# Rescheduling phase boundaries in the fused attention and MoE kernel: startup loads, first FFN transposes, slot lists, routed-unit DMA order and the final residual adds

A Trainium2 kernel in raw Bass for eight cores, reviewed for correctness before it was run.

## The reference

~~~python
import numpy as np
import jax
import jax.numpy as jnp
def _softmax(x, axis=-1):
    return jax.nn.softmax(x, axis=axis)
def _gelu(x):
    return jax.nn.gelu(x, approximate=True)
def _silu(x):
    return jax.nn.silu(x)
def _sigmoid(x):
    return jax.nn.sigmoid(x)
def _layernorm(x, axis=-1, eps=1e-5):
    m = jnp.mean(x, axis=axis, keepdims=True)
    v = jnp.var(x, axis=axis, keepdims=True)
    return (x - m) / jnp.sqrt(v + eps)
def _scatter_add(tgt, idx, src, axis=0):
    return tgt.at[idx].add(src)
def _segment_sum(src, seg, n):
    return jax.ops.segment_sum(src, seg, n)
kernel_name = 'mk_sandwich_d1_jaxref_1024_4b3356'
def setup_inputs(seed: int = 0):
    np.random.seed(seed)
    _w = jnp.asarray
    def _L0_attn_setup():
        import jax, jax.numpy as jnp
        import numpy as np
        B, S, D = (4, 2048, 1024)
        key = jax.random.key(seed)
        ks = jax.random.split(key, 7)
        s = 1.0 / np.sqrt(D)
        return {'x': jax.random.normal(ks[0], (B, S, D), dtype=jnp.float32), 'Wq': jax.random.normal(ks[1], (D, D), dtype=jnp.float32) * s, 'bq': jnp.zeros((D,), dtype=jnp.float32), 'Wk': jax.random.normal(ks[2], (D, D), dtype=jnp.float32) * s, 'bk': jnp.zeros((D,), dtype=jnp.float32), 'Wv': jax.random.normal(ks[3], (D, D), dtype=jnp.float32) * s, 'bv': jnp.zeros((D,), dtype=jnp.float32)}
    _L0_attn_in = _L0_attn_setup()
    def _L0_ffn_setup():
        import jax, jax.numpy as jnp
        import numpy as np
        from jax import lax
        DIM = 1024
        N_EXPERTS = 16
        TOPK = 4
        N_GROUPS = 4
        TOPK_GROUPS = 2
        ROUTE_SCALE = 1.0
        INTER = 512
        SHARED_INTER = 2 * INTER
        def _gate(x, gate_w):
            T = x.shape[0]
            logits = x @ gate_w.T
            scores = jax.nn.softmax(logits.astype(jnp.float32), axis=-1)
            original_scores = scores
            g = scores.reshape(T, N_GROUPS, N_EXPERTS // N_GROUPS)
            group_scores = g.max(axis=-1)
            _, gidx = lax.top_k(group_scores, TOPK_GROUPS)
            gmask = jnp.zeros_like(group_scores).at[jnp.arange(T)[:, None], gidx].set(1.0)
            masked = (g * gmask[..., None]).reshape(T, N_EXPERTS)
            _, indices = lax.top_k(masked, TOPK)
            weights = jnp.take_along_axis(original_scores, indices, axis=1)
            weights = weights * ROUTE_SCALE
            return (weights.astype(x.dtype), indices)
        key = jax.random.key(seed)
        ks = jax.random.split(key, 8)
        s = lambda fan_in: 1.0 / np.sqrt(fan_in)
        return {'x': jax.random.normal(ks[0], (2, 1024, DIM), dtype=jnp.float32), 'gate_w': jax.random.normal(ks[1], (N_EXPERTS, DIM), dtype=jnp.float32) * s(DIM), 'w1': jax.random.normal(ks[2], (N_EXPERTS, DIM, INTER), dtype=jnp.float32) * s(DIM), 'w2': jax.random.normal(ks[3], (N_EXPERTS, INTER, DIM), dtype=jnp.float32) * s(INTER), 'w3': jax.random.normal(ks[4], (N_EXPERTS, DIM, INTER), dtype=jnp.float32) * s(DIM), 'ws1': jax.random.normal(ks[5], (DIM, SHARED_INTER), dtype=jnp.float32) * s(DIM), 'ws2': jax.random.normal(ks[6], (SHARED_INTER, DIM), dtype=jnp.float32) * s(SHARED_INTER), 'ws3': jax.random.normal(ks[7], (DIM, SHARED_INTER), dtype=jnp.float32) * s(DIM)}
    _L0_ffn_in = _L0_ffn_setup()
    _d = {
        "L0_attn_x": _L0_attn_in["x"],
        "L0_attn_Wq": _L0_attn_in["Wq"],
        "L0_attn_bq": _L0_attn_in["bq"],
        "L0_attn_Wk": _L0_attn_in["Wk"],
        "L0_attn_bk": _L0_attn_in["bk"],
        "L0_attn_Wv": _L0_attn_in["Wv"],
        "L0_attn_bv": _L0_attn_in["bv"],
        "L0_ffn_gate_w": _L0_ffn_in["gate_w"],
        "L0_ffn_w1": _L0_ffn_in["w1"],
        "L0_ffn_w2": _L0_ffn_in["w2"],
        "L0_ffn_w3": _L0_ffn_in["w3"],
        "L0_ffn_ws1": _L0_ffn_in["ws1"],
        "L0_ffn_ws2": _L0_ffn_in["ws2"],
        "L0_ffn_ws3": _L0_ffn_in["ws3"],
    }
    _x0 = _d["L0_attn_x"]
    _d["L0_attn_x"] = jax.random.normal(jax.random.fold_in(jax.random.key(seed), 1), (16, 2048, 1024), dtype=_x0.dtype)
    del _x0
    return _d
def reference(L0_attn_x, L0_attn_Wq, L0_attn_bq, L0_attn_Wk, L0_attn_bk, L0_attn_Wv, L0_attn_bv, L0_ffn_gate_w, L0_ffn_w1, L0_ffn_w2, L0_ffn_w3, L0_ffn_ws1, L0_ffn_ws2, L0_ffn_ws3):
    def _L0_attn_ref(x, Wq, bq, Wk, bk, Wv, bv):
        import jax, jax.numpy as jnp
        import numpy as np
        B, S, D = (4, 2048, 1024)
        q = jnp.einsum('bsd,ed->bse', x, Wq) + bq
        k = jnp.einsum('bsd,ed->bse', x, Wk) + bk
        v = jnp.einsum('bsd,ed->bse', x, Wv) + bv
        d_k = k.shape[-1]
        scores = jnp.einsum('bqd,bkd->bqk', q, k) / jnp.sqrt(jnp.float32(d_k))
        weights = jax.nn.softmax(scores, axis=-1)
        out = jnp.einsum('bqk,bqd->bkd', weights, v)
        return out
    def _L0_ffn_ref(x, gate_w, w1, w2, w3, ws1, ws2, ws3):
        import jax, jax.numpy as jnp
        import numpy as np
        from jax import lax
        DIM = 1024
        N_EXPERTS = 16
        TOPK = 4
        N_GROUPS = 4
        TOPK_GROUPS = 2
        ROUTE_SCALE = 1.0
        INTER = 512
        SHARED_INTER = 2 * INTER
        def _gate(x, gate_w):
            T = x.shape[0]
            logits = x @ gate_w.T
            scores = jax.nn.softmax(logits.astype(jnp.float32), axis=-1)
            original_scores = scores
            g = scores.reshape(T, N_GROUPS, N_EXPERTS // N_GROUPS)
            group_scores = g.max(axis=-1)
            _, gidx = lax.top_k(group_scores, TOPK_GROUPS)
            gmask = jnp.zeros_like(group_scores).at[jnp.arange(T)[:, None], gidx].set(1.0)
            masked = (g * gmask[..., None]).reshape(T, N_EXPERTS)
            _, indices = lax.top_k(masked, TOPK)
            weights = jnp.take_along_axis(original_scores, indices, axis=1)
            weights = weights * ROUTE_SCALE
            return (weights.astype(x.dtype), indices)
        shape = x.shape
        xt = x.reshape(-1, DIM)
        T = xt.shape[0]
        weights, indices = _gate(xt, gate_w)
        c = jnp.zeros((T, N_EXPERTS), dtype=xt.dtype)
        c = c.at[jnp.arange(T)[:, None], indices].add(weights)
        h1 = jnp.einsum('td,edi->tei', xt, w1)
        h3 = jnp.einsum('td,edi->tei', xt, w3)
        a = jax.nn.silu(h1) * h3
        y = jnp.einsum('tei,eid,te->td', a, w2, c)
        z = jax.nn.silu(xt @ ws1) * (xt @ ws3) @ ws2
        return (y + z).reshape(shape)
    x = L0_attn_x
    x = x + _layernorm(_L0_attn_ref(_layernorm(x, axis=-1), L0_attn_Wq, L0_attn_bq, L0_attn_Wk, L0_attn_bk, L0_attn_Wv, L0_attn_bv), axis=-1)
    x = x + _layernorm(_L0_ffn_ref(_layernorm(x, axis=-1), L0_ffn_gate_w, L0_ffn_w1, L0_ffn_w2, L0_ffn_w3, L0_ffn_ws1, L0_ffn_ws2, L0_ffn_ws3), axis=-1)
    return x
~~~

## The kernel before

This version passed the check below.

Parts that the change does not touch are left out, as marked.

~~~python
import numpy as np
import contextlib
import itertools
import concourse.bass as bass
import concourse.mybir as mybir
from concourse.bass_utils import run_bass_kernel_spmd
F32 = mybir.dt.float32
BF16 = mybir.dt.bfloat16
I32 = mybir.dt.int32
U32 = mybir.dt.uint32
AF = mybir.ActivationFunctionType
ALU = mybir.AluOpType
AX = mybir.AxisListType
P = 128
D = 1024
DS = D // P
INTER = 512
NEXP = 16
TOPK = 4
EPS = 1e-5
NCORES = 8
NB = 2
S = 2048
TT = S // P
NT = NB * TT
NTOK = NB * S
CH = 512
NCH = S // CH
ISQ = 1.0 / 32.0
FAR = 4096
DUMP = NTOK
RT = (NTOK * TOPK - 256) // 256 + NEXP
NI = 2 * RT
NBLK = NTOK // 256
NA = 7
ROW = 528
UNITS = [("A", k) for k in range(NA)] + [("R", i) for i in range(RT)] + [("B", k) for k in range(NA, NBLK)]
NU = len(UNITS)
FIRST_B = NA + RT
HALVES = [1 if kind == "R" else 2 for kind, _ in UNITS]
H0 = [sum(HALVES[:n]) for n in range(NU)]
PAIRS = []
# ... lines 43 to 47 left out
COMB = [2 * blk + q for _, blk, _ in PAIRS for q in range(2)]
# ... lines 49 to 71 left out
def build():
    nc = bass.Bass("TRN2", target_bir_lowering=False, dynamic_dma_scratch_size=8192)
    x_in = nc.dram_tensor("x", [NTOK, D], F32, kind="ExternalInput").ap()
    Wq = nc.dram_tensor("Wq", [P, DS * D], F32, kind="ExternalInput").ap()
    Wk = nc.dram_tensor("Wk", [P, DS * D], F32, kind="ExternalInput").ap()
    WvTd = nc.dram_tensor("Wv", [P, DS * D], F32, kind="ExternalInput").ap()
    bqkd = nc.dram_tensor("bqbk", [P, 2 * DS], F32, kind="ExternalInput").ap()
    bvd = nc.dram_tensor("bv", [1, D], F32, kind="ExternalInput").ap()
    gwTd = nc.dram_tensor("gate_w", [P, DS * NEXP], F32, kind="ExternalInput").ap()
    w1 = nc.dram_tensor("w1", [NEXP * P, 4096], F32, kind="ExternalInput").ap()
    w2 = nc.dram_tensor("w2", [NEXP * P, 4096], F32, kind="ExternalInput").ap()
    w3 = nc.dram_tensor("w3", [NEXP * P, 4096], F32, kind="ExternalInput").ap()
    ws1 = nc.dram_tensor("ws1", [P, DS * D], F32, kind="ExternalInput").ap()
    ws2 = nc.dram_tensor("ws2", [P, DS * D], F32, kind="ExternalInput").ap()
    ws3 = nc.dram_tensor("ws3", [P, DS * D], F32, kind="ExternalInput").ap()
    out_t = nc.dram_tensor("out", [NTOK, D], F32, kind="ExternalOutput").ap()
    x1d = nc.dram_tensor("x1d", [NTOK, D], F32, kind="Internal").ap()
    xn2d = nc.dram_tensor("xn2d", [NTOK, ROW], F32, kind="Internal").ap()
    accd = nc.dram_tensor("accd", [NTOK + 256, D], F32, kind="Internal").ap()
    wb1 = nc.dram_tensor("wb1", [NEXP * P, 4096], BF16, kind="Internal").ap()
    wb3 = nc.dram_tensor("wb3", [NEXP * P, 4096], BF16, kind="Internal").ap()
    wb2 = nc.dram_tensor("wb2", [NEXP * P, 4096], BF16, kind="Internal").ap()
    with contextlib.ExitStack() as ctx:
        ent = ctx.enter_context
        def sb(name, cols, dt):
            return ent(nc.sbuf_tensor(name, [P, cols], dt))
# ... lines 98 to 114 left out
        EK = sb("EK", NT * TOPK, F32)
        bvr = sb("bvr", D, F32)
        urep = sb("urep", D, BF16)
        XNB = sb("XNB", 2048, BF16)
        XS = sb("XS", 2048, F32)
        RA = sb("RA", 16384, F32)
        RV = sb("RV", 16384, BF16)
        RG = sb("RG", 8192, F32)
        RX = sb("RX", 16384, BF16)
        RM = sb("RM", 8192, BF16)
        RT_ = sb("RT", 8192, BF16)
        PS = ent(nc.psum_tensor("PS", [P, 4096], F32))
        def sem(name):
            return ent(nc.semaphore(name))
# ... lines 129 to 137 left out
        t_T, t_V, t_u, t_b, t_M, t_G = [sem("t_" + n) for n in ("T", "V", "u", "b", "M", "G")]
        t_sc, t_av, t_gt, t_gm, t_gr = [sem("t_" + n) for n in ("sc", "av", "gt", "gm", "gr")]
        t_x, t_h1, t_h3, t_y, t_p1, t_tot, t_oh = [sem("t_" + n) for n in ("x", "h1", "h3", "y", "p1", "tot", "oh")]
        v_own, v_bq, v_bG, v_st1, v_n1, v_r, v_V = [sem("v_" + n) for n in ("own", "bq", "bG", "st1", "n1", "r", "V")]
        v_nb, v_vs, v_sta, v_ma, v_x1, v_stb, v_mb = [sem("v_" + n) for n in ("nb", "vs", "sta", "ma", "x1", "stb", "mb")]
        v_lmax, v_sm, v_ek, v_mm, v_p1, v_pos, v_I, v_idx = [sem("v_" + n) for n in ("lmax", "sm", "ek", "mm", "p1", "pos", "I", "idx")]
        v_sidx, v_cw, v_mul, v_y, v_z, v_stc, v_mc = [sem("v_" + n) for n in ("sidx", "cw", "mul", "y", "z", "stc", "mc")]
        s_sd1, s_xnT, s_u, s_M, s_G, s_exp = [sem("s_" + n) for n in ("sd1", "xnT", "u", "M", "G", "exp")]
        s_sda, s_t, s_sdb, s_xn2, s_xfT, s_lgT, s_lg, s_lexp = [sem("s_" + n) for n in ("sda", "t", "sdb", "xn2", "xfT", "lgT", "lg", "lexp")]
        s_xT, s_silu, s_y, s_sdc, s_nrm = [sem("s_" + n) for n in ("xT", "silu", "y", "sdc", "nrm")]
        g_own, g_zero, g_const, g_xb, g_late, g_o = [sem("g_" + n) for n in ("own", "zero", "const", "xb", "late", "o")]
        block = ent(nc.Block())
        RAb = RA[:].bitcast(BF16)
# ... lines 151 to 222 left out
        Y = [RA[:, 10240 + i * 1024:10240 + (i + 1) * 1024] for i in range(4)]
# ... lines 224 to 226 left out
        EOH = RT_[:, 12 * ROW:12 * ROW + RT * NEXP]
        XT = [XS[:].bitcast(BF16)[:, i * 2048:(i + 1) * 2048] for i in range(2)]
# ... lines 229 to 261 left out
        def y_evicted(eng, n, q, dh):
            kind, i = UNITS[n]
            if kind == "A":
                eng.wait_ge(s_y, 4 * n + 2 * q + dh + 1)
            elif kind == "R" and dh == 0:
                eng.wait_ge(s_y, 4 * NA + 2 * i + q + 1)
            elif kind == "R":
                eng.wait_ge(v_y, 2 * i + q + 1)
            else:
                eng.wait_ge(v_z, 4 * (n - FIRST_B) + 2 * q + dh + 1)
        def xg_landed(eng, n):
            routed = UNITS[n][0] == "R"
            turns = [m for m in range(n % 3, n + 1, 3) if (UNITS[m][0] == "R") == routed]
            eng.wait_ge((d_xg if routed else d_xs)[n % 3], 32 * len(turns))
        def y_free(eng, n, q):
            kind, i = UNITS[n]
            if n >= 2 and UNITS[n - 2][0] == "A":
                eng.wait_ge(d_y[(2 * n + q) % 4], 16 * (n // 2))
            elif n >= 2:
                eng.wait_ge(d_add[q], 16 * (i - 1))
        def all_added(eng):
            for q in range(2):
                eng.wait_ge(d_add[q], 16 * RT)
        @block.sync
        def _(q):
            for gti in range(TT):
                if gti == 2:
                    q.dma_start(out=bqk[:], in_=bqkd).then_inc(d_small, 16)
                    q.dma_start(out=gwT[:], in_=gwTd).then_inc(d_small, 16)
                    q.dma_start(out=bvr[:], in_=bvd.to_broadcast([P, D])).then_inc(d_small, 16)
                if gti >= 4:
                    q.wait_ge(v_n1, gti - 3)
                q.dma_start(out=xs(gti), in_=rows(x_in, gti)).then_inc(d_x0[gti % 4], 16)
            q.wait_ge(g_zero, 1)
            q.wait_ge(t_M, 1)
            for r in range(2 * NA, NT + 2):
                q.dma_start(out=rows(accd, r), in_=zero).then_inc(d_zero, 16)
            def store_scores(b):
                q.wait_ge(v_sm, b + 1)
# ... lines 301 to 333 left out
            def load_rows(n):
                q.wait_ge(t_x, 2 * (n - 3) + 2)
                if UNITS[n - 3][0] == "R":
                    q.wait_ge(v_cw, 2 * (UNITS[n - 3][1] + 1))
                for k in range(2):
                    q.wait_ge(d_xns[k], 16 * (NT // 2))
                for h in range(2):
                    q.dma_start(out=Xw[n % 3][:, h * ROW:h * ROW + 512],
                                in_=rows(xn2d, 2 * UNITS[n][1] + h)[:, 0:512]).then_inc(d_xs[n % 3], 16)
            def store_z(n):
                for h in range(2):
                    m = 2 * n + h
                    q.wait_ge(s_y, 4 * n + 2 * h + 2)
                    q.dma_start(out=rows(accd, 2 * UNITS[n][1] + h), in_=Y[m % 4]).then_inc(d_y[m % 4], 16)
            for n in range(NA):
                if 3 <= n + 2 < NA:
# ... lines 350 to 355 left out
            def load_x1(c):
                if c >= 8:
                    q.wait_ge(d_out[c % 8], 16 * (c // 8))
                q.dma_start(out=x1l[c % 8], in_=rows(x1d, COMB[c])).then_inc(d_x1l[c % 8], 16)
            def load_acc(c):
                if c >= 8:
                    q.wait_ge(g_o, c - 7)
                q.dma_start(out=acc[c % 8], in_=rows(accd, COMB[c])).then_inc(d_acc[c % 8], 16)
            q.wait_ge(v_sidx, 1)
            for c in range(8):
                load_x1(c)
            for n in range(FIRST_B, FIRST_B + 3):
                load_rows(n)
            loaded = FIRST_B + 3
            all_added(q)
            for c in range(8):
                load_acc(c)
            for pair, (n, blk, kind) in enumerate(PAIRS):
                while loaded < min(n + 4, NU):
                    load_rows(loaded)
                    loaded += 1
                for c in (2 * pair, 2 * pair + 1):
                    q.wait_ge(g_o, c + 1)
                    q.dma_start(out=rows(out_t, COMB[c]), in_=x1l[c % 8]).then_inc(d_out[c % 8], 16)
                    if c + 8 < NT:
                        load_acc(c + 8)
                        load_x1(c + 8)
            for i in range(8):
                q.wait_ge(d_out[i], 16 * NT // 8)
        @block.gpsimd
        def _(g):
# ... lines 387 to 396 left out
            own.after(g.iota(smx[:, 0:1].bitcast(I32), pattern=[[1, 1]], base=0, channel_multiplier=1))
            g.tensor_copy(pcol[:], smx[:, 0:1].bitcast(I32))
            g.affine_select(out=identb[:], in_=identb[:], compare_op=ALU.not_equal,
                            fill=1.0, base=0, pattern=[[-1, P]], channel_multiplier=1)
            g.affine_select(out=identf[:], in_=identf[:], compare_op=ALU.not_equal,
                            fill=1.0, base=0, pattern=[[-1, P]], channel_multiplier=1).then_inc(g_const, 1)
            g.wait_ge(v_n1, 3)
            g.dma_start(out=Wq_b, in_=Wq).then_inc(d_wq, 16)
            g.dma_start(out=Wk_b, in_=Wk).then_inc(d_wk, 16)
            pieces = iter([(src, dst, e) for e in range(NEXP) for src, dst in ((w1, wb1), (w3, wb3), (w2, wb2))])
            cast = itertools.count()
            def convert():
                k = next(cast)
                if k >= 4:
                    g.wait_ge(d_cast[k % 4], 16 * (k // 4))
                src, dst, e = next(pieces)
                g.dma_start(out=rows(dst, e), in_=rows(src, e)).then_inc(d_cast[k % 4], 16)
            for b in range(NB):
# ... lines 415 to 427 left out
                if b == 1:
                    g.wait_ge(v_n1, NT)
                    g.memset(Lt, 1.0)
                    g.memset(onesb, 1.0)
# ... lines 432 to 448 left out
            def load_w(dst, src, i, landed):
                g.indirect_dma_start(out=dst, out_offset=None, in_=src,
                                     in_offset=bass.IndirectOffsetOnAxis(ap=col(widx, i), axis=0),
                                     bounds_check=last_w, oob_is_err=False).then_inc(landed, 16)
            def gather_x(n):
                i = UNITS[n][1]
                g.wait_ge(t_x, 2 * (n - 3) + 2)
                if i >= 3:
                    g.wait_ge(v_cw, 2 * (i - 2))
                for h in range(2):
                    g.indirect_dma_start(out=Xw[n % 3][:, h * ROW:(h + 1) * ROW], out_offset=None, in_=xn2d,
                                         in_offset=bass.IndirectOffsetOnAxis(ap=col(lidx, 2 * i + h), axis=0),
                                         bounds_check=last_x, oob_is_err=False).then_inc(d_xg[n % 3], 16)
            for j in range(8):
                g.wait_ge(t_h1, 2 * j + 1)
                convert()
            assert next(pieces, None) is None
            def add_rows(i):
                n = NA + i
                for h in range(2):
                    if i >= 1:
                        g.wait_ge(d_add[h], 16 * i)
                    g.wait_ge(v_y, 2 * i + h + 1)
                    g.wait_ge(s_y, 4 * NA + 2 * i + h + 1)
                for h in range(2):
                    g.indirect_dma_start(out=accd, out_offset=bass.IndirectOffsetOnAxis(ap=col(sidx, 2 * i + h), axis=0),
                                         in_=Y[(2 * n + h) % 4], in_offset=None, bounds_check=last_a, oob_is_err=True,
                                         compute_op=ALU.add).then_inc(d_add[h], 16)
            g.wait_ge(d_score, 32)
            g.wait_ge(v_idx, 1)
            for k in range(4):
                g.wait_ge(d_cast[k], 16 * 3 * NEXP // 4)
            for k in range(2):
                g.wait_ge(d_xns[k], 16 * (NT // 2))
# ... lines 483 to 488 left out
            gather_x(NA + 2)
            for i in range(RT):
                n = NA + i
                if i + 1 < RT:
                    g.wait_ge(t_h1, 2 * (H0[n] + 1))
                    load_w(W1, wb1, i + 1, d_w1)
                if i >= 1:
                    g.wait_ge(t_y, 4 * n)
                    load_w(W2, wb2, i, d_w2)
                if i + 3 < RT:
                    gather_x(n + 3)
                if i + 1 < RT:
                    g.wait_ge(t_h3, 2 * (H0[n] + 1))
                    load_w(W3, wb3, i + 1, d_w3)
                if i == 0:
                    g.wait_ge(v_sidx, 1)
                    g.wait_ge(d_zero, 16 * (NT + 2 - 2 * NA))
                    for k in range(4):
                        g.wait_ge(d_y[k], 16 * (2 * NA // 4 + (k < 2 * NA % 4)))
                else:
                    add_rows(i - 1)
            add_rows(RT - 1)
            def add_x1(c):
                g.wait_ge(s_nrm, c + 1)
                g.wait_ge(d_x1l[c % 8], 16 * (c // 8 + 1))
                g.tensor_tensor(out=x1l[c % 8], in0=acc[c % 8], in1=x1l[c % 8], op=ALU.add).then_inc(g_o, 1)
            for c in range(NT):
                add_x1(c)
        @block.tensor
        def _(t):
            t.wait_ge(g_const, 1)
            def rows_T(gti):
                t.wait_ge(v_n1, gti + 1)
                if gti >= TT:
                    t.wait_ge(s_xnT, gti)
                elif gti >= 2:
                    t.wait_ge(s_xnT, gti - 1)
                pb = 6 + gti % 2 if gti < TT else 7
                for a in range(DS):
                    ins = t.transpose(bankb(pb)[:, a * P:(a + 1) * P], xnb(gti)[:, a * P:(a + 1) * P], identb[:])
                ins.then_inc(t_T, 1)
            def values(gti):
                tile = gti % TT
                t.wait_ge(s_xnT, gti + 1)
                if gti >= 2:
                    t.wait_ge(v_V, gti - 1)
                if tile < 2 and gti >= TT:
                    t.wait_ge(s_t, gti - 1)
                for eh in range(2):
                    if gti == 0:
# ... lines 539 to 544 left out
            def project(b):
                for cc in range(NCH):
                    for j in range(DS):
# ... lines 548 to 550 left out
                        if k < 2:
                            t.wait_ge(s_M, 16)
                            t.wait_ge(s_xnT, TT)
                        if b == 1 and cc == 0 and j < 2:
                            t.wait_ge(s_xfT, TT)
# ... lines 556 to 576 left out
            def attend(b, kb):
# ... lines 578 to 582 left out
                if kb >= 2:
                    t.wait_ge(s_t, i - 1)
                for qc in range(TT):
                    if kb == 0:
# ... lines 587 to 605 left out
                    ins = t.matmul(bank(6)[0:NEXP, 0:P], gwT[:, a * NEXP:(a + 1) * NEXP],
                                   xfT[i % 2][:, a * P:(a + 1) * P], start=(a == 0), stop=(a == DS - 1))
                ins.then_inc(t_gm, 1)
            def gate_R(i):
                t.wait_ge(s_lgT, i + 1)
                t.transpose(bank(6)[:, P:P + NEXP], lgT[0:NEXP, :], identf[0:NEXP, 0:NEXP]).then_inc(t_gr, 1)
            def attend_all(b):
                for kb in range(TT):
                    i = b * TT + kb
                    attend(b, kb)
                    if b == 0 and kb >= 1:
                        rows_T(TT + kb - 1)
                    if kb >= 2:
                        gate_T(i - 2)
                    if kb >= 4:
                        gate_R(i - 4)
                    if kb >= 3:
                        gate_mm(i - 3)
            rows_T(0)
            rows_T(1)
            for gti in range(TT):
                if gti + 2 < TT:
                    rows_T(gti + 2)
                values(gti)
            t.wait_ge(d_wq, 16)
            t.wait_ge(v_bq, 1)
            for h in range(2):
                for a in range(DS):
                    ins = t.matmul(bank(4 + h), bkb[:, a * P:(a + 1) * P], Wq_b[:, a * D + h * 512:a * D + (h + 1) * 512],
                                   start=(a == 0), stop=(a == DS - 1))
            ins.then_inc(t_u, 1)
            t.wait_ge(d_wk, 16)
            t.wait_ge(s_xnT, TT)
            for j in range(DS):
                for a in range(DS):
# ... lines 641 to 671 left out
                    gate_mm(15)
                if gti == TT + 8:
                    gate_R(15)
            project(1)
            scores(1)
            attend_all(1)
            def unit_T(n, q):
                kind, i = UNITS[n]
                xg_landed(t, n)
                if n == 0 and q == 0:
                    t.wait_ge(s_xnT, NT)
                if 2 * n + q >= 1:
                    t.wait_ge(s_xT, 2 * n + q)
                for a in range(DS):
                    ins = t.transpose(bankb(7)[:, a * P:(a + 1) * P], Xg[n % 3][:, q * 2 * ROW + a * P:q * 2 * ROW + (a + 1) * P], identb[:])
                ins.then_inc(t_x, 1)
            def hidden(n, hf, first):
                kind, i = UNITS[n]
                hh = H0[n] + hf
                if kind == "R":
                    t.wait_ge(d_w1 if first else d_w3, 16 * (i + 1))
                elif n == 0 and hf == 0:
                    t.wait_ge(d_sw, 80)
                if hf == 0 and first:
                    t.wait_ge(s_xT, 2 * n + 2)
                W = (W1 if first else W3) if kind == "R" else (SW1 if first else SW3)
                wide = INTER if kind == "R" else 2 * INTER
                for j in range(2):
                    if hh >= 1 and first:
                        t.wait_ge(s_silu, 2 * (hh - 1) + j + 1)
                    elif hh >= 1:
                        t.wait_ge(v_mul, 2 * (hh - 1) + j + 1)
                    elif first:
                        t.wait_ge(s_t, NT)
                    else:
                        t.wait_ge(s_t, NT)
                    for gp in (2 * j, 2 * j + 1):
                        for a in range(DS):
                            c0 = a * wide + hf * INTER + gp * P
                            ins = t.matmul(bank((0 if first else 2) + j)[:, (gp % 2) * 256:(gp % 2 + 1) * 256],
                                           W[:, c0:c0 + P], XT[n % 2][:, a * 256:(a + 1) * 256],
                                           start=(a == 0), stop=(a == DS - 1))
                    ins.then_inc(t_h1 if first else t_h3, 1)
            def down(n):
                kind, i = UNITS[n]
                if kind == "R":
                    t.wait_ge(d_w2, 16 * (i + 1))
                t.wait_ge(v_mul, 2 * (H0[n] + HALVES[n]))
                W = W2 if kind == "R" else SW2
                na = 4 * HALVES[n]
                for q in range(2):
                    for dh in range(2):
                        if (before := y_before(n, q, dh)) is not None:
                            y_evicted(t, *before)
                        elif n == 0:
                            t.wait_ge(s_lg, NT)
                            t.wait_ge(s_xfT, NT)
                        else:
                            t.wait_ge(v_idx, 1)
                        for a in range(na):
                            ins = t.matmul(bank(y_bank(n, q, dh)), ab[n % 2][:, a * 256 + q * P:a * 256 + (q + 1) * P],
                                           W[:, a * D + dh * 512:a * D + (dh + 1) * 512],
                                           start=(a == 0), stop=(a == na - 1))
                        ins.then_inc(t_y, 1)
            def slots(tt):
                t.wait_ge(v_I, tt + 1)
                for k in range(4):
                    ins = t.matmul(bank(4)[:, 0:2 * NI], Jb[tt % 4][:, k * P:(k + 1) * P],
                                   I2[tt % 4][:, k * 2 * NI:(k + 1) * 2 * NI],
                                   start=(tt == 0 and k == 0), stop=(tt == NT - 1 and k == 3))
                ins.then_inc(t_oh, 1)
            def slots_at(n, part):
                pair = 4 * (n - 2) + part - 2
                if n < NA and 0 <= pair < NT // 2:
                    if pair == 0:
                        t.wait_ge(v_pos, 1)
                    slots(2 * pair)
                    slots(2 * pair + 1)
            unit_T(0, 0)
            unit_T(0, 1)
            for n in range(NU):
                if n + 1 < NU and n != NA - 1:
                    unit_T(n + 1, 0)
                hidden(n, 0, True)
                slots_at(n, 0)
                if n == 0:
                    gate_T(30)
                    gate_R(28)
                    gate_mm(29)
                if n >= 1:
                    down(n - 1)
                if n + 1 < NU and n != NA - 1:
                    unit_T(n + 1, 1)
                hidden(n, 0, False)
                slots_at(n, 1)
                if n == 0:
# ... lines 768 to 770 left out
                if HALVES[n] == 2:
# ... lines 772 to 776 left out
                    if n == 1:
                        t.wait_ge(v_mm, 1)
                        t.wait_ge(g_late, 1)
                        t.wait_ge(s_xfT, NT)
                        t.matmul(bank(4), Lt, Mm, start=True, stop=True).then_inc(t_p1, 1)
                    hidden(n, 1, False)
                    slots_at(n, 3)
                    if n == 0:
                        gate_R(31)
                    if n == 1:
                        t.wait_ge(v_p1, 1)
                        t.matmul(bank(4), onesb, Mm, start=True, stop=True).then_inc(t_tot, 1)
                if n == NA - 1:
                    unit_T(n + 1, 0)
                    unit_T(n + 1, 1)
            down(NU - 1)
        @block.scalar
        def _(s):
            def sd(slot, ready, done, n=1):
                s.wait_ge(*ready)
                if n == 1:
                    s.activation(rstd(slot), var(slot), AF.Sqrt, bias=col(epsc, 0)).then_inc(done, 1)
                else:
                    v4 = lnm[:, 4 * slot:4 * (slot + n)].rearrange("p (s c) -> p s c", c=4)
                    s.activation(v4[:, :, 2:3], v4[:, :, 1:2], AF.Sqrt, bias=col(epsc, 0)).then_inc(done, 1)
            def take_xnT(gti):
                tile = gti % TT
                s.wait_ge(t_T, gti + 1)
                pb = 6 + gti % 2 if gti < TT else 7
                s.copy(blocks(xnT[:], DS)[:, :, tile * P:(tile + 1) * P], blocks(bankb(pb), DS)).then_inc(s_xnT, 1)
            def take_G(b):
                for cc in range(NCH):
                    for j in range(DS):
# ... lines 810 to 819 left out
                        s.activation(GT[:, j * S + cc * CH:j * S + (cc + 1) * CH], bank(4 + k % 2), AF.Identity,
                                     bias=col(bG, j), scale=1.0).then_inc(s_G, 1)
            def soft(b):
                for qb in range(TT):
# ... lines 824 to 827 left out
                    s.activation(Ab[:, qb * S:(qb + 1) * S], bank(4 * (qb % 2), 4), AF.Exp,
                                 bias=col(smx, 8 + i % 2), scale=ISQ, accum_out=col(smx, 4 + i % 2)).then_inc(s_exp, 1)
            def take_xfT(i):
                s.wait_ge(t_gt, i + 1)
                if i >= 2:
                    s.wait_ge(t_gm, i - 1)
                s.copy(xfT[i % 2][:, 0:512], bank(4))
                s.copy(xfT[i % 2][:, 512:1024], bank(5)).then_inc(s_xfT, 1)
            def take_logits(last, i):
                if i is not None:
                    s.wait_ge(t_gm, i + 1)
                if last is not None:
                    s.wait_ge(t_gr, last + 1)
                    s.copy(Sc[:, last * NEXP:(last + 1) * NEXP], bank(6)[:, P:P + NEXP]).then_inc(s_lg, 1)
                if i is not None:
                    s.copy(lgT[0:NEXP, :], bank(6)[0:NEXP, 0:P]).then_inc(s_lgT, 1)
            def normalize(b, kb):
                i = b * TT + kb
                sd(2 + kb % 2, (v_sta, i + 1), s_sda)
                if b == 0:
                    sd(kb % 2, (v_st1, TT + kb + 1), s_sd1)
                s.wait_ge(v_ma, i + 1)
                if i >= 3:
                    s.wait_ge(t_gt, i - 2)
                    s.wait_ge(g_xb, i - 2)
                s.activation(tb[kb % 3], bank(2 * (kb % 2), 2), AF.Identity, bias=mrstd(2 + kb % 2),
                             scale=rstd(2 + kb % 2)).then_inc(s_t, 1)
                if b == 0 and kb >= 1:
                    take_xnT(TT + kb - 1)
                if kb >= 2:
                    take_xfT(i - 2)
                sd(4 + kb % 2, (v_stb, i + 1), s_sdb)
                s.wait_ge(v_mb, i + 1)
                s.activation(tb[kb % 3], xr[kb % 2], AF.Identity, bias=mrstd(4 + kb % 2),
                             scale=rstd(4 + kb % 2)).then_inc(s_xn2, 1)
                if kb >= 3:
                    take_logits(i - 4 if kb >= 4 else None, i - 3)
            s.wait_ge(g_const, 1)
# ... lines 866 to 871 left out
            s.wait_ge(t_u, 1)
            s.copy(urep[:], bank(4, 2)).then_inc(s_u, 1)
            for k in range(16):
                s.wait_ge(t_M, k + 1)
                s.copy(M[:, k * 512:(k + 1) * 512], bank(4 + k % 2)).then_inc(s_M, 1)
            take_G(0)
            soft(0)
# ... lines 879 to 887 left out
            s.wait_ge(v_lmax, 1)
            s.activation(Sc[:, 0:256], Sc[:, 0:256], AF.Exp).then_inc(s_lexp, 1)
            take_G(1)
            soft(1)
            for kb in range(TT):
                normalize(1, kb)
            def take_XT(n, q):
                s.wait_ge(t_x, 2 * n + q + 1)
                if n >= 2:
                    s.wait_ge(t_h3, 2 * (H0[n - 2] + HALVES[n - 2]))
                s.copy(blocks(XT[n % 2], DS)[:, :, q * P:(q + 1) * P], blocks(bankb(7), DS)).then_inc(s_xT, 1)
            def silus(n, hf):
                hh = H0[n] + hf
                for j in range(2):
                    s.wait_ge(t_h1, 2 * hh + j + 1)
                    if hh >= 2:
                        s.wait_ge(v_mul, 2 * (hh - 2) + j + 1)
                    s.activation(silu[hh % 2][:, j * 512:(j + 1) * 512], bank(j), AF.Silu).then_inc(s_silu, 1)
            def take_y(n):
                kind, i = UNITS[n]
                for q in range(2):
                    m = 2 * n + q
                    for dh in range(2 if kind == "A" else 1):
                        s.wait_ge(t_y, 4 * n + 2 * q + dh + 1)
                        y_free(s, n, q)
                        if kind == "A":
                            s.copy(Y[m % 4][:, dh * 512:(dh + 1) * 512], bank(y_bank(n, q, dh))).then_inc(s_y, 1)
                        else:
                            s.wait_ge(v_cw, 2 * i + q + 1)
                            s.activation(Y[m % 4][:, 0:512], bank(y_bank(n, q, 0)), AF.Identity, bias=0.0,
                                         scale=col(wslot, 2 * i + q)).then_inc(s_y, 1)
            def combined(n, half):
                for p in range(len(PAIRS)):
# ... lines 921 to 923 left out
                for p in range(len(PAIRS)):
                    if norm_at(p) == (n, half):
                        for c in (2 * p, 2 * p + 1):
                            s.wait_ge(v_mc, c + 1)
                            s.activation(acc[c % 8], acc[c % 8], AF.Identity, bias=mrstd(6 + c % 4),
                                         scale=rstd(6 + c % 4)).then_inc(s_nrm, 1)
            take_XT(0, 0)
            take_XT(0, 1)
            for n in range(NU):
                if n + 1 < NU and n != NA - 1:
                    take_XT(n + 1, 0)
                silus(n, 0)
                if n == 0:
                    take_xfT(30)
                    take_logits(28, 29)
                if 1 <= n <= FIRST_B:
                    take_y(n - 1)
                combined(n, 1)
                if n + 1 < NU and n != NA - 1:
                    take_XT(n + 1, 1)
                if n == 0:
                    take_xfT(31)
                    take_logits(29, 30)
                if HALVES[n] == 2:
                    silus(n, 1)
                    if n == 0:
                        take_logits(30, 31)
                        take_logits(31, None)
                        s.wait_ge(v_lmax, 2)
                        s.activation(Sc[:, 256:512], Sc[:, 256:512], AF.Exp).then_inc(s_lexp, 1)
                if n == NA - 1:
                    take_XT(n + 1, 0)
                    take_XT(n + 1, 1)
                combined(n, 2)
            for half in (1, 2, 3):
                combined(NU, half)
        @block.vector
        def _(v):
            own = Chain(v, v_own)
# ... lines 963 to 974 left out
            def norm1(gti):
                own.after(inverse(gti % 2, (s_sd1, gti + 1)))
                if gti == TT:
                    v.wait_ge(d_zero, 16 * (NT + 2 - 2 * NA))
                if gti >= TT + 2:
                    v.wait_ge(t_T, gti - 1)
                v.tensor_scalar(out=xnb(gti), in0=xs(gti), scalar1=rstd(gti % 2), scalar2=mrstd(gti % 2),
                                op0=ALU.mult, op1=ALU.add).then_inc(v_n1, 1)
            def key_share(gti):
                v.wait_ge(v_n1, gti + 1)
                if gti >= 1:
                    v.wait_ge(v_r, gti)
                out = junk if gti < TT else xs(gti).bitcast(BF16)[:, 0:D]
                v.scalar_tensor_tensor(out=out, in0=xnb(gti), scalar=1.0, in1=urep[:], op0=ALU.mult, op1=ALU.mult,
                                       accum_out=col(rq, gti)).then_inc(v_r, 1)
            def take_V(gti):
                tile = gti % TT
# ... lines 992 to 994 left out
                v.tensor_tensor(out=V[:, tile * D:(tile + 1) * D], in0=bank(2 * (gti % 2), 2), in1=bvr[:],
                                op=ALU.add).then_inc(v_V, 1)
            def peak(i):
                nm, t1, nb = col(smx, i % 2), col(smx, 2 + i % 2), col(smx, 8 + i % 2)
# ... lines 999 to 1246 left out
            v.tensor_reduce(out=bG[:], in_=bank(6)[:, 0:24].rearrange("p (j c) -> p j c", c=3), axis=AX.X,
                            op=ALU.add).then_inc(v_bG, 1)
            soft(0)
            for kb in range(TT):
                residual(0, kb)
            for gti in range(TT, NT):
                take_V(gti)
            choose(0)
            soft(1)
            for kb in range(TT):
                residual(1, kb)
            def slots_for(n, part):
                pair = 4 * (n - 2) + part - 2
                if n < NA and 0 <= pair < NT // 2:
                    slots(2 * pair)
                    slots(2 * pair + 1)
            for n in range(NA):
                slots_for(n, 1)
                muls(n, 0)
                if n == 2:
                    owners()
                slots_for(n, 2)
                slots_for(n, 3)
                muls(n, 1)
                if n == 0:
                    choose(1)
                    members()
                if n == 1:
                    places()
                slots_for(n + 1, 0)
            lists()
            for n in range(NA, FIRST_B):
                slot_weights(n)
                if n > NA:
                    take_y(n - 1)
                muls(n, 0)
            take_y(FIRST_B - 1)
# ... lines 1284 to 1299 left out
                        for c in (2 * p, 2 * p + 1):
                            combine_first(c, blk)
                            combine_rest(c, blk)
                        if p >= 1:
                            combine_inverse(p - 1)
            combine_inverse(len(PAIRS) - 1)
    return nc
def by_partition(w):
    w = np.asarray(w)
    n, c = w.shape[-2:]
    t = w.reshape(-1, n // P, P, c).transpose(0, 2, 1, 3)
    return np.ascontiguousarray(t.reshape(-1, n // P * c))
def kernel(**inputs):
# ... lines 1313 to 1331 left out
~~~

## The change

The change removes idle time where the kernel passes from one phase to the next. Startup weight loads wait until the x tiles are under way. The first FFN unit is transposed inside the last attention iterations, and the slot lists are built before the last shared-unit multiply. In the routed loop each half's accumulate DMA goes out as soon as that half is ready, and gathers are issued earlier. At the end, rows are prefetched one unit further ahead, and the last two residual adds move from GpSimd to the Vector engine.

~~~diff
--- before.py
+++ after.py
@@ -140,9 +140,9 @@
         t_x, t_h1, t_h3, t_y, t_p1, t_tot, t_oh = [sem("t_" + n) for n in ("x", "h1", "h3", "y", "p1", "tot", "oh")]
         v_own, v_bq, v_bG, v_st1, v_n1, v_r, v_V = [sem("v_" + n) for n in ("own", "bq", "bG", "st1", "n1", "r", "V")]
         v_nb, v_vs, v_sta, v_ma, v_x1, v_stb, v_mb = [sem("v_" + n) for n in ("nb", "vs", "sta", "ma", "x1", "stb", "mb")]
         v_lmax, v_sm, v_ek, v_mm, v_p1, v_pos, v_I, v_idx = [sem("v_" + n) for n in ("lmax", "sm", "ek", "mm", "p1", "pos", "I", "idx")]
-        v_sidx, v_cw, v_mul, v_y, v_z, v_stc, v_mc = [sem("v_" + n) for n in ("sidx", "cw", "mul", "y", "z", "stc", "mc")]
+        v_sidx, v_cw, v_mul, v_y, v_z, v_stc, v_mc, v_o = [sem("v_" + n) for n in ("sidx", "cw", "mul", "y", "z", "stc", "mc", "o")]
         s_sd1, s_xnT, s_u, s_M, s_G, s_exp = [sem("s_" + n) for n in ("sd1", "xnT", "u", "M", "G", "exp")]
         s_sda, s_t, s_sdb, s_xn2, s_xfT, s_lgT, s_lg, s_lexp = [sem("s_" + n) for n in ("sda", "t", "sdb", "xn2", "xfT", "lgT", "lg", "lexp")]
         s_xT, s_silu, s_y, s_sdc, s_nrm = [sem("s_" + n) for n in ("xT", "silu", "y", "sdc", "nrm")]
         g_own, g_zero, g_const, g_xb, g_late, g_o = [sem("g_" + n) for n in ("own", "zero", "const", "xb", "late", "o")]
@@ -284,9 +284,9 @@
                 eng.wait_ge(d_add[q], 16 * RT)
         @block.sync
         def _(q):
             for gti in range(TT):
-                if gti == 2:
+                if gti == 4:
                     q.dma_start(out=bqk[:], in_=bqkd).then_inc(d_small, 16)
                     q.dma_start(out=gwT[:], in_=gwTd).then_inc(d_small, 16)
                     q.dma_start(out=bvr[:], in_=bvd.to_broadcast([P, D])).then_inc(d_small, 16)
                 if gti >= 4:
@@ -370,13 +370,16 @@
             all_added(q)
             for c in range(8):
                 load_acc(c)
             for pair, (n, blk, kind) in enumerate(PAIRS):
-                while loaded < min(n + 4, NU):
+                while loaded < min(n + 5, NU):
                     load_rows(loaded)
                     loaded += 1
                 for c in (2 * pair, 2 * pair + 1):
-                    q.wait_ge(g_o, c + 1)
+                    if c < NT - 2:
+                        q.wait_ge(g_o, c + 1)
+                    else:
+                        q.wait_ge(v_o, c - NT + 3)
                     q.dma_start(out=rows(out_t, COMB[c]), in_=x1l[c % 8]).then_inc(d_out[c % 8], 16)
                     if c + 8 < NT:
                         load_acc(c + 8)
                         load_x1(c + 8)
@@ -399,10 +402,11 @@
             g.affine_select(out=identb[:], in_=identb[:], compare_op=ALU.not_equal,
                             fill=1.0, base=0, pattern=[[-1, P]], channel_multiplier=1)
             g.affine_select(out=identf[:], in_=identf[:], compare_op=ALU.not_equal,
                             fill=1.0, base=0, pattern=[[-1, P]], channel_multiplier=1).then_inc(g_const, 1)
-            g.wait_ge(v_n1, 3)
+            g.wait_ge(v_n1, 9)
             g.dma_start(out=Wq_b, in_=Wq).then_inc(d_wq, 16)
+            g.wait_ge(v_n1, 13)
             g.dma_start(out=Wk_b, in_=Wk).then_inc(d_wk, 16)
             pieces = iter([(src, dst, e) for e in range(NEXP) for src, dst in ((w1, wb1), (w3, wb3), (w2, wb2))])
             cast = itertools.count()
             def convert():
@@ -462,19 +466,23 @@
             for j in range(8):
                 g.wait_ge(t_h1, 2 * j + 1)
                 convert()
             assert next(pieces, None) is None
-            def add_rows(i):
+            def add_rows(i, h):
                 n = NA + i
-                for h in range(2):
-                    if i >= 1:
-                        g.wait_ge(d_add[h], 16 * i)
-                    g.wait_ge(v_y, 2 * i + h + 1)
-                    g.wait_ge(s_y, 4 * NA + 2 * i + h + 1)
-                for h in range(2):
-                    g.indirect_dma_start(out=accd, out_offset=bass.IndirectOffsetOnAxis(ap=col(sidx, 2 * i + h), axis=0),
-                                         in_=Y[(2 * n + h) % 4], in_offset=None, bounds_check=last_a, oob_is_err=True,
-                                         compute_op=ALU.add).then_inc(d_add[h], 16)
+                if i == 0 and h == 0:
+                    g.wait_ge(v_sidx, 1)
+                    g.wait_ge(d_zero, 16 * (NT + 2 - 2 * NA))
+                    for k in range(4):
+                        g.wait_ge(d_y[k], 16 * (2 * NA // 4 + (k < 2 * NA % 4)))
+                if i >= 1:
+                    g.wait_ge(d_add[0], 16 * i)
+                    g.wait_ge(d_add[1], 16 * i)
+                g.wait_ge(v_y, 2 * i + h + 1)
+                g.wait_ge(s_y, 4 * NA + 2 * i + h + 1)
+                g.indirect_dma_start(out=accd, out_offset=bass.IndirectOffsetOnAxis(ap=col(sidx, 2 * i + h), axis=0),
+                                     in_=Y[(2 * n + h) % 4], in_offset=None, bounds_check=last_a, oob_is_err=True,
+                                     compute_op=ALU.add).then_inc(d_add[h], 16)
             g.wait_ge(d_score, 32)
             g.wait_ge(v_idx, 1)
             for k in range(4):
                 g.wait_ge(d_cast[k], 16 * 3 * NEXP // 4)
@@ -491,29 +499,26 @@
                 n = NA + i
                 if i + 1 < RT:
                     g.wait_ge(t_h1, 2 * (H0[n] + 1))
                     load_w(W1, wb1, i + 1, d_w1)
+                if i + 3 < RT:
+                    gather_x(n + 3)
                 if i >= 1:
                     g.wait_ge(t_y, 4 * n)
                     load_w(W2, wb2, i, d_w2)
-                if i + 3 < RT:
-                    gather_x(n + 3)
+                    add_rows(i - 1, 0)
                 if i + 1 < RT:
                     g.wait_ge(t_h3, 2 * (H0[n] + 1))
                     load_w(W3, wb3, i + 1, d_w3)
-                if i == 0:
-                    g.wait_ge(v_sidx, 1)
-                    g.wait_ge(d_zero, 16 * (NT + 2 - 2 * NA))
-                    for k in range(4):
-                        g.wait_ge(d_y[k], 16 * (2 * NA // 4 + (k < 2 * NA % 4)))
-                else:
-                    add_rows(i - 1)
-            add_rows(RT - 1)
+                if i >= 1:
+                    add_rows(i - 1, 1)
+            for h in range(2):
+                add_rows(RT - 1, h)
             def add_x1(c):
                 g.wait_ge(s_nrm, c + 1)
                 g.wait_ge(d_x1l[c % 8], 16 * (c // 8 + 1))
                 g.tensor_tensor(out=x1l[c % 8], in0=acc[c % 8], in1=x1l[c % 8], op=ALU.add).then_inc(g_o, 1)
-            for c in range(NT):
+            for c in range(NT - 2):
                 add_x1(c)
         @block.tensor
         def _(t):
             t.wait_ge(g_const, 1)
@@ -608,8 +613,18 @@
                 ins.then_inc(t_gm, 1)
             def gate_R(i):
                 t.wait_ge(s_lgT, i + 1)
                 t.transpose(bank(6)[:, P:P + NEXP], lgT[0:NEXP, :], identf[0:NEXP, 0:NEXP]).then_inc(t_gr, 1)
+            def unit_T(n, q):
+                kind, i = UNITS[n]
+                xg_landed(t, n)
+                if n == 0 and q == 0:
+                    t.wait_ge(s_xnT, NT)
+                if 2 * n + q >= 1:
+                    t.wait_ge(s_xT, 2 * n + q)
+                for a in range(DS):
+                    ins = t.transpose(bankb(7)[:, a * P:(a + 1) * P], Xg[n % 3][:, q * 2 * ROW + a * P:q * 2 * ROW + (a + 1) * P], identb[:])
+                ins.then_inc(t_x, 1)
             def attend_all(b):
                 for kb in range(TT):
                     i = b * TT + kb
                     attend(b, kb)
@@ -618,15 +633,16 @@
                     if kb >= 2:
                         gate_T(i - 2)
                     if kb >= 4:
                         gate_R(i - 4)
+                    if b == 1 and kb in (13, 14):
+                        unit_T(0, kb - 13)
                     if kb >= 3:
                         gate_mm(i - 3)
             rows_T(0)
-            rows_T(1)
             for gti in range(TT):
-                if gti + 2 < TT:
-                    rows_T(gti + 2)
+                if gti + 1 < TT:
+                    rows_T(gti + 1)
                 values(gti)
             t.wait_ge(d_wq, 16)
             t.wait_ge(v_bq, 1)
             for h in range(2):
@@ -674,18 +690,8 @@
                     gate_R(15)
             project(1)
             scores(1)
             attend_all(1)
-            def unit_T(n, q):
-                kind, i = UNITS[n]
-                xg_landed(t, n)
-                if n == 0 and q == 0:
-                    t.wait_ge(s_xnT, NT)
-                if 2 * n + q >= 1:
-                    t.wait_ge(s_xT, 2 * n + q)
-                for a in range(DS):
-                    ins = t.transpose(bankb(7)[:, a * P:(a + 1) * P], Xg[n % 3][:, q * 2 * ROW + a * P:q * 2 * ROW + (a + 1) * P], identb[:])
-                ins.then_inc(t_x, 1)
             def hidden(n, hf, first):
                 kind, i = UNITS[n]
                 hh = H0[n] + hf
                 if kind == "R":
@@ -701,9 +707,9 @@
                         t.wait_ge(s_silu, 2 * (hh - 1) + j + 1)
                     elif hh >= 1:
                         t.wait_ge(v_mul, 2 * (hh - 1) + j + 1)
                     elif first:
-                        t.wait_ge(s_t, NT)
+                        t.wait_ge(s_t, NT - 1)
                     else:
                         t.wait_ge(s_t, NT)
                     for gp in (2 * j, 2 * j + 1):
                         for a in range(DS):
@@ -726,9 +732,9 @@
                         elif n == 0:
                             t.wait_ge(s_lg, NT)
                             t.wait_ge(s_xfT, NT)
                         else:
-                            t.wait_ge(v_idx, 1)
+                            t.wait_ge(v_sidx, 1)
                         for a in range(na):
                             ins = t.matmul(bank(y_bank(n, q, dh)), ab[n % 2][:, a * 256 + q * P:a * 256 + (q + 1) * P],
                                            W[:, a * D + dh * 512:a * D + (dh + 1) * 512],
                                            start=(a == 0), stop=(a == na - 1))
@@ -740,26 +746,28 @@
                                    I2[tt % 4][:, k * 2 * NI:(k + 1) * 2 * NI],
                                    start=(tt == 0 and k == 0), stop=(tt == NT - 1 and k == 3))
                 ins.then_inc(t_oh, 1)
             def slots_at(n, part):
-                pair = 4 * (n - 2) + part - 2
+                pair = 4 * (n - 2) + part - 3
                 if n < NA and 0 <= pair < NT // 2:
                     if pair == 0:
                         t.wait_ge(v_pos, 1)
                     slots(2 * pair)
                     slots(2 * pair + 1)
-            unit_T(0, 0)
-            unit_T(0, 1)
             for n in range(NU):
+                if n == NA:
+                    down(n - 1)
+                    unit_T(n, 0)
+                    unit_T(n, 1)
                 if n + 1 < NU and n != NA - 1:
                     unit_T(n + 1, 0)
                 hidden(n, 0, True)
                 slots_at(n, 0)
                 if n == 0:
                     gate_T(30)
                     gate_R(28)
                     gate_mm(29)
-                if n >= 1:
+                if n >= 1 and n != NA:
                     down(n - 1)
                 if n + 1 < NU and n != NA - 1:
                     unit_T(n + 1, 1)
                 hidden(n, 0, False)
@@ -785,11 +793,8 @@
                         gate_R(31)
                     if n == 1:
                         t.wait_ge(v_p1, 1)
                         t.matmul(bank(4), onesb, Mm, start=True, stop=True).then_inc(t_tot, 1)
-                if n == NA - 1:
-                    unit_T(n + 1, 0)
-                    unit_T(n + 1, 1)
             down(NU - 1)
         @block.scalar
         def _(s):
             def sd(slot, ready, done, n=1):
@@ -840,8 +845,13 @@
                     s.wait_ge(t_gr, last + 1)
                     s.copy(Sc[:, last * NEXP:(last + 1) * NEXP], bank(6)[:, P:P + NEXP]).then_inc(s_lg, 1)
                 if i is not None:
                     s.copy(lgT[0:NEXP, :], bank(6)[0:NEXP, 0:P]).then_inc(s_lgT, 1)
+            def take_XT(n, q):
+                s.wait_ge(t_x, 2 * n + q + 1)
+                if n >= 2:
+                    s.wait_ge(t_h3, 2 * (H0[n - 2] + HALVES[n - 2]))
+                s.copy(blocks(XT[n % 2], DS)[:, :, q * P:(q + 1) * P], blocks(bankb(7), DS)).then_inc(s_xT, 1)
             def normalize(b, kb):
                 i = b * TT + kb
                 sd(2 + kb % 2, (v_sta, i + 1), s_sda)
                 if b == 0:
@@ -855,8 +865,10 @@
                 if b == 0 and kb >= 1:
                     take_xnT(TT + kb - 1)
                 if kb >= 2:
                     take_xfT(i - 2)
+                if b == 1 and kb in (13, 14):
+                    take_XT(0, kb - 13)
                 sd(4 + kb % 2, (v_stb, i + 1), s_sdb)
                 s.wait_ge(v_mb, i + 1)
                 s.activation(tb[kb % 3], xr[kb % 2], AF.Identity, bias=mrstd(4 + kb % 2),
                              scale=rstd(4 + kb % 2)).then_inc(s_xn2, 1)
@@ -890,13 +902,8 @@
             take_G(1)
             soft(1)
             for kb in range(TT):
                 normalize(1, kb)
-            def take_XT(n, q):
-                s.wait_ge(t_x, 2 * n + q + 1)
-                if n >= 2:
-                    s.wait_ge(t_h3, 2 * (H0[n - 2] + HALVES[n - 2]))
-                s.copy(blocks(XT[n % 2], DS)[:, :, q * P:(q + 1) * P], blocks(bankb(7), DS)).then_inc(s_xT, 1)
             def silus(n, hf):
                 hh = H0[n] + hf
                 for j in range(2):
                     s.wait_ge(t_h1, 2 * hh + j + 1)
@@ -926,18 +933,20 @@
                         for c in (2 * p, 2 * p + 1):
                             s.wait_ge(v_mc, c + 1)
                             s.activation(acc[c % 8], acc[c % 8], AF.Identity, bias=mrstd(6 + c % 4),
                                          scale=rstd(6 + c % 4)).then_inc(s_nrm, 1)
-            take_XT(0, 0)
-            take_XT(0, 1)
             for n in range(NU):
+                if n == NA:
+                    take_y(n - 1)
+                    take_XT(n, 0)
+                    take_XT(n, 1)
                 if n + 1 < NU and n != NA - 1:
                     take_XT(n + 1, 0)
                 silus(n, 0)
                 if n == 0:
                     take_xfT(30)
                     take_logits(28, 29)
-                if 1 <= n <= FIRST_B:
+                if 1 <= n <= FIRST_B and n != NA:
                     take_y(n - 1)
                 combined(n, 1)
                 if n + 1 < NU and n != NA - 1:
                     take_XT(n + 1, 1)
@@ -950,11 +959,8 @@
                         take_logits(30, 31)
                         take_logits(31, None)
                         s.wait_ge(v_lmax, 2)
                         s.activation(Sc[:, 256:512], Sc[:, 256:512], AF.Exp).then_inc(s_lexp, 1)
-                if n == NA - 1:
-                    take_XT(n + 1, 0)
-                    take_XT(n + 1, 1)
                 combined(n, 2)
             for half in (1, 2, 3):
                 combined(NU, half)
         @block.vector
@@ -1255,9 +1261,9 @@
             soft(1)
             for kb in range(TT):
                 residual(1, kb)
             def slots_for(n, part):
-                pair = 4 * (n - 2) + part - 2
+                pair = 4 * (n - 2) + part - 3
                 if n < NA and 0 <= pair < NT // 2:
                     slots(2 * pair)
                     slots(2 * pair + 1)
             for n in range(NA):
@@ -1266,16 +1272,17 @@
                 if n == 2:
                     owners()
                 slots_for(n, 2)
                 slots_for(n, 3)
+                if n == NA - 1:
+                    lists()
                 muls(n, 1)
                 if n == 0:
                     choose(1)
                     members()
                 if n == 1:
                     places()
                 slots_for(n + 1, 0)
-            lists()
             for n in range(NA, FIRST_B):
                 slot_weights(n)
                 if n > NA:
                     take_y(n - 1)
@@ -1302,8 +1309,12 @@
                             combine_rest(c, blk)
                         if p >= 1:
                             combine_inverse(p - 1)
             combine_inverse(len(PAIRS) - 1)
+            for c in (NT - 2, NT - 1):
+                v.wait_ge(s_nrm, c + 1)
+                v.wait_ge(d_x1l[c % 8], 16 * (c // 8 + 1))
+                v.tensor_tensor(out=x1l[c % 8], in0=acc[c % 8], in1=x1l[c % 8], op=ALU.add).then_inc(v_o, 1)
     return nc
 def by_partition(w):
     w = np.asarray(w)
     n, c = w.shape[-2:]
~~~

## The check

The check is the build for the chip, then a run in the instruction-level simulator with its race detector on. The run must end, and the outputs must be finite and agree with the reference within bounds. The ways it can end:

A. it passes
B. a data race: two accesses to the same memory (SBUF, PSUM or DRAM) that nothing orders, a PSUM bank conflict among them
C. a semaphore race: a wait that different increments can meet, or an increment or clear that is not ordered with a wait and can change what the wait sees
D. deadlock or hang: instructions wait on each other for ever, whether the build finds the cycle, the simulator stops, or the run times out
E. NaN or inf turns up in an output or on the way
F. wrong values: finite, but they differ from the reference by more than the check allows
G. a read of memory that was never written or still holds another tile's data, or an access out of bounds
H. the build refuses the kernel: no space, an operand or instruction that the hardware rules do not allow, or a check of the builder such as low-precision accumulation
I. the chip stops the program with an error

## The review, before the run

Sizes: RT = 79, NA = 7, FIRST_B = 86, NU = 95, NT = 32.

**Early `unit_T(0, q)` (least trusted).** PE now waits for `d_xs[0]` at kb = 13 of batch 1. If sync issued unit 0's load only after its last batch-1 store, this would deadlock. The sync lines that load units 0–2 are not shown.
- By size, `Xw` fills `RT_[:, 0:12*ROW]`. `RT_` most plausibly held Wv, which is dead before `project(1)`.
- Blocks 0–2 are batch-0 rows, so an early load is possible and natural.
- Bank 7: the batch-1 scores in it were consumed by `soft(1)` before attention used them. `rows_T` uses it only before `project(1)`, and `s_xnT >= NT` is still waited. Gating uses banks 4–6.
- Scalar reaches `take_XT(0,0)` after `take_xfT(i-2)`. That needs `gate_T(i-2)`, which PE issues before `unit_T`. `gate_R(i-4)` needs `lgT` from the previous `normalize`. No cycle.
- `XT[0]` lies in XS, whose batch-1 x tiles were finished before `soft(1)`. `xr` and `tb` cannot share XS, since batch 0 uses both at once.

**`s_t >= NT - 1`.** kb = 14 wrote banks 0–1 and kb = 15 wrote banks 2–3. The first `hidden` writes only banks 0 and 1. The 31st `s_t` follows `v_sta` and `v_ma` for that tile, so the Vector reads are done too. Banks 2–3 keep `NT`.

**Slots and lists.** `4*(n-2)+part-3` gives pair 0 at (2,3) and pair 15 at (6,2). All 16 pairs are covered, identically on PE and Vector.
- `lists()` needs 32 `t_oh`. The last follows `hidden(6,1,True)`, which needs `silus(6,0)` and not `muls(6,1)`. No cycle.
- The first R-unit use of bank 4 waits for `v_sidx`, and also for `muls(7,0)`, which follows `lists` in Vector order.

**n == NA.** PE runs `down(6)`, `unit_T(7,0)`, `unit_T(7,1)`. Scalar runs `take_y(6)`, `take_XT(7,0)`, `take_XT(7,1)`. The orders match. The `n != NA` guards prevent duplicates, so `t_y` and `s_y` keep their counts.

**Routed DMA order.** `gather_x(n+3)` waits for `t_x >= 2n+2` and `v_cw >= 2(i+1)`. Vector's `slot_weights(n)` comes before `take_y(n-1)` and needs neither W2(i) nor W3(i+1).
- `add_rows(i-1,0)` now precedes the W3(i+1) load. It needs `silus(n,0)` and `take_y(n-1)`, which rest on W1(i) and W2(i-1), both issued earlier.
- Y reuse needs `d_add[q] >= 16*(i-1)`, which `add_rows(i-2,q)` supplies one loop trip earlier.
- Accumulates: the Trainium skill's "DMA: Bandwidth & Descriptors" says overlapping accumulates on the same bytes lose writes. Every add waits for both `d_add[0]` and `d_add[1]` of the previous unit. Only the two halves of one unit overlap, as before.
- Each `d_add[h]` reaches 16·79, which is what `all_added` expects. Zeroing and z stores are still waited before the first add.

**Deeper row prefetch.** `load_rows(n+4)` waits for `t_x` of unit n+1, which PE issues in iteration n after `down(n-1)`. That can depend on combining the previous unit. At pair p, sync has already issued acc loads through pair p+3, so the combine can proceed. `(n+4)%3` is unit n+1's slot.

**Last adds.** GpSimd stops at c = 29. Vector waits for `s_nrm` and `d_x1l` for c = 30 and 31. Sync waits for `v_o` 1 and 2. `load_acc` never needs `g_o` above 24. Vector issues the last `combine_inverse` before waiting, so Scalar can finish.

**Startup.** The small loads are issued before the `v_n1` wait in the same trip, so `take_V` gets `bvr`. The longer Wq and Wk waits depend only on `norm1`, which needs neither weight. One-ahead `rows_T` asks for less of `v_n1` before `values(gti)`, and its `s_xnT` bank guard is unchanged.

Operands, dtypes and arithmetic are unchanged apart from the engine of two fp32 adds. One more semaphore is no problem.

Chances: A 0.76, B 0.07, C 0.02, D 0.10, E 0.01, F 0.02, G 0.01, H 0.01, I 0.00.

Forecast: A.

## The result

The version passed the check. It also gave the right result on a Trainium2 chip.

## Which parts matter

Each of these was run through the same check:

- the change without its part at lines 466 to 515 (from `def add_rows(i):`) of the kernel before: failed with a data race ("RaceCondition: Single-core race (core 0) / READ(RG) without proper synchronization with prior op WRITE(RG) which is Pool instruction #692, but this READ is only synchronized with Pool instructions through #685. / Prior Instruction I-2432 :  PL TensorTensor out=[dt.float32@RG_set+6144:[[8192, 128], [1, 1024]]] in=[dt.float32@RV_set+6144:[[8192, 128], [1, 1024]], dt.float32@RG_set+6144:[[8192, 128], [1, 1024]]] op=AluOpType.add  update:S[g_o]++1")
- the change without its part at lines 612 to 705 (from `def attend_all(b):`) of the kernel before: deadlocked ("DeadlockException: Deadlock detected! / simulate(): machine quiescent with 5 timeline(s) still parked — deadlock: /   core 0 I-20190: parked on SemWait { wait: SyncWait { sync_type: semaphore, id: 174, ant_name: Some("t_x"), wait_mode: sem_ge_imm, wait_value: Some(1), wait_reg: None }, receive_overhead_ns: 4 }")

## Why

The change mostly moves work between engines and between trips. The early transposes, the slot pairs and the last two adds hold because both sides of each handover moved together.

**First FFN transposes.** PE now calls `unit_T(0, kb - 13)` in `attend_all(1)`, and Scalar calls `take_XT(0, kb - 13)` in `normalize(1, kb)`, both at kb 13 and 14.
- Scalar's first wait is `t_x` >= 2·0+0+1 = 1. PE meets it at kb 13, after `gate_R(25)`, whose `lgT` came from `take_logits(24, 25)` at kb 12. `unit_T(0, 1)` needs `s_xT` >= 1, which Scalar has raised by then.
- The run without lines 612 to 705 decides this. It drops the calls in `attend_all` but keeps the removal of `unit_T(0, 0)` and `unit_T(0, 1)` before the unit loop.
- In code order, Scalar's waiter sits in `normalize(1, 13)`. PE's first remaining `t_x` increment is `unit_T(1, 0)` in unit trip n = 0, after `attend_all(1)`. Scalar waits for that call, and that call waits for `s_xT` >= 2, which only the parked Scalar can raise. Among the code shown, the printed wait on `t_x` with value 1 fits only `take_XT(0, 0)`.
- Counted, not run: calling PE's part one trip later would also hang. `gate_R(26)` at kb 14 needs the logits that Scalar copies at kb 13 after its transpose copy.

**Last two adds.** GpSimd stops with `range(NT - 2)`, Vector adds c = 30 and 31, and sync waits for `v_o` 1 and 2.
- `load_acc` never needs `g_o` above 31-7 = 24, so the 30 remaining increments suffice.
- The run without lines 466 to 515 keeps GpSimd's `range(NT)`, so both engines add the last two tiles. The simulator reported a READ(RG) not ordered after a Pool `TensorTensor` that raises `g_o`.
- Offset 6144 is slot 6 of 1024 columns, so c is 6, 14, 22 or 30. For c of 6, 14 and 22 sync waits for that very add before storing, and Vector adds only c = 30 and 31, so c = 30 is left.
- #692 minus #685 is 7. If the counter advances once per add, the reader knew Pool only through c = 23, which is `g_o` = 24, the highest value that `load_acc` waits for. Sync, having waited for `g_o` >= 30, would know more. That points to Vector's add as the reader; the message does not name it.
- Counted, not run: keeping sync's `g_o` wait for c = 30 would ask for 31 of 30 increments and hang.

**PSUM banks.** `attend(1, 14)` uses banks 0 and 1, and its eviction is the 31st `s_t`, so `NT - 1` is right for the first `hidden`. Banks 2 and 3 keep `NT`. The first `hidden` also waits for `s_xT` >= 2, which Scalar raises after that `s_t`.

**Slots and lists.** `4 * (n - 2) + part - 3` gives pair 0 at (2,3) and pair 15 at (6,2), on PE and Vector alike. `lists()` follows `slots_for(6, 2)`, Vector's last call that builds a pair, and stands before `muls(6, 1)`. PE's call for part 2 is left out above; by the pattern of the printed calls, its last pair comes after `hidden(6, 1, True)`, which does not need that multiply.

**Accumulate DMAs.** Each half waits for both `d_add[0]` and `d_add[1]` at 16·i, so units never overlap. Within a unit the two halves may overlap, as before.

**Not settled.** Both runs removed half of a handover, and the first stopped at the double add. Neither tests the split of `add_rows`, the startup waits, the `NT - 1` wait, the slot shift or the deeper prefetch separately. Several definitions, `lists()` and sync's loads of units 0 to 2 are left out above; for them only the pass of the whole speaks.

## On a chip

The version also gave the right result on a Trainium2 chip; other inputs and other timings remain open. The Trainium skill's page "DMA: Bandwidth & Descriptors" says that accumulates overlapping on the same bytes lose additions. The two halves of a routed unit may be in flight together, so their real rows must differ; the code that builds those row lists is left out above, and nothing shown tests other timings.

## The review in hindsight

The forecast was right. Two steps decided it, and the runs with parts left out bear both out. The first was matching PE and Scalar trip by trip for the early transposes: "Scalar reaches `take_XT(0,0)` after `take_xfT(i-2)`. That needs `gate_T(i-2)`, which PE issues before `unit_T`." That handover is the one that deadlocks when PE's half is removed, and the review had rated D as its second most likely letter.

The second was counting the split of the final adds: "GpSimd stops at c = 29. Vector waits for `s_nrm` and `d_x1l` for c = 30 and 31. Sync waits for `v_o` 1 and 2." Without GpSimd's shorter loop, that is where the race appears.

The placement of `xr`, `tb` and `Xw` was inferred from sizes and lifetimes, since their definitions are left out, and the review hedged its guess about what `RT_` held before with "most plausibly". For the first `hidden` it could have added that `s_xT` >= 2 already stands behind the 31st `s_t`, a second reason that the weaker wait is safe.

## What to carry to other kernels

When work moves from one engine or trip to another, check the removal and the addition as one pair. In these runs, a leftover copy of the final adds gave a data race, and a missing copy of the first transposes gave a deadlock. Find the increment that each moved wait depends on, and check that nothing before it on the other engine waits for a signal that the waiter raises only after that wait. For a loop divided between two engines, recount every semaphore that the old loop fed.
